# Attention evacuation lag and ACT issue order; router logits computed transposed with replicated weights and turned back on the tensor engine

A Trainium2 kernel in raw Bass, reviewed for correctness before it was run.

## The reference

~~~python
import numpy as np
import jax
import jax.numpy as jnp
def _softmax(x, axis=-1):
    return jax.nn.softmax(x, axis=axis)
def _gelu(x):
    return jax.nn.gelu(x, approximate=True)
def _silu(x):
    return jax.nn.silu(x)
def _sigmoid(x):
    return jax.nn.sigmoid(x)
def _layernorm(x, axis=-1, eps=1e-05):
    m = jnp.mean(x, axis=axis, keepdims=True)
    v = jnp.var(x, axis=axis, keepdims=True)
    return (x - m) / jnp.sqrt(v + eps)
def _scatter_add(tgt, idx, src, axis=0):
    return tgt.at[idx].add(src)
def _segment_sum(src, seg, n):
    return jax.ops.segment_sum(src, seg, n)
kernel_name = 'mk_recurrent_d2_jaxref_r8_3ecdf3'
def setup_inputs(seed: int=0):
    np.random.seed(seed)
    _w = jnp.asarray
    def _L0_attn_setup():
        import jax, jax.numpy as jnp
        import numpy as np
        from jax import lax
        H, P, N, G, K, CHUNK = (64, 64, 128, 1, 4, 32)
        D_MODEL = 256
        D_INNER = H * P
        CONV_DIM = D_INNER + 2 * G * N
        EPS = 1e-05
        def _mamba2_forward(hidden_states, in_proj_w, conv_w, conv_b, dt_bias, A_log, D_param, norm_w, out_proj_w):
            b, l, _ = hidden_states.shape
            c = l // CHUNK
            proj = hidden_states @ in_proj_w
            gate = proj[..., :D_INNER]
            hbc = proj[..., D_INNER:D_INNER + CONV_DIM]
            dt = proj[..., D_INNER + CONV_DIM:]
            xt = hbc.transpose(0, 2, 1)
            y = lax.conv_general_dilated(xt, conv_w[:, None, :], window_strides=(1,), padding=[(K - 1, 0)], feature_group_count=CONV_DIM, dimension_numbers=('NCH', 'OIH', 'NCH'))
            hbc = jax.nn.silu(y + conv_b[None, :, None]).transpose(0, 2, 1)
            per_g = D_INNER // G
            hg = hbc.reshape(b, l, G, per_g + 2 * N)
            x = hg[..., :per_g].reshape(b, l, H, P)
            Bm = hg[..., per_g:per_g + N]
            Cm = hg[..., per_g + N:]
            hpg = H // G
            Bh = jnp.repeat(Bm, hpg, axis=2)
            Ch = jnp.repeat(Cm, hpg, axis=2)
            dt = jax.nn.softplus(dt + dt_bias)
            A = -jnp.exp(A_log)
            x_c = x.reshape(b, c, CHUNK, H, P)
            B_c = Bh.reshape(b, c, CHUNK, H, N)
            C_c = Ch.reshape(b, c, CHUNK, H, N)
            dt_c = dt.reshape(b, c, CHUNK, H)
            dA = dt_c * A[None, None, None, :]
            cum = jnp.cumsum(dA, axis=2)
            diff = cum[:, :, :, None, :] - cum[:, :, None, :, :]
            i = jnp.arange(CHUNK)
            mask = i[:, None] >= i[None, :]
            decay = jnp.exp(jnp.where(mask[None, None, :, :, None], diff, -jnp.inf))
            scores = jnp.einsum('bcihn,bcjhn->bcijh', C_c, B_c) * decay * dt_c[:, :, None, :, :]
            Y_diag = jnp.einsum('bcijh,bcjhp->bcihp', scores, x_c)
            decay_states = jnp.exp(cum[:, :, -1:, :] - cum)
            states = jnp.einsum('bclh,bclhn,bclhp->bchpn', decay_states * dt_c, B_c, x_c)
            chunk_decay = jnp.exp(cum[:, :, -1, :])
            def step(prev, inp):
                st, cd = inp
                new = cd[:, :, None, None] * prev + st
                return (new, prev)
            init = jnp.zeros((b, H, P, N), hidden_states.dtype)
            _, prev_states = lax.scan(step, init, (jnp.moveaxis(states, 1, 0), jnp.moveaxis(chunk_decay, 1, 0)))
            prev_states = jnp.moveaxis(prev_states, 0, 1)
            state_decay_out = jnp.exp(cum)
            Y_off = jnp.einsum('bclhn,bchpn,bclh->bclhp', C_c, prev_states, state_decay_out)
            yh = (Y_diag + Y_off).reshape(b, l, H, P) + D_param[None, None, :, None] * x
            yr = yh.reshape(b, l, D_INNER)
            hidden = yr * jax.nn.silu(gate)
            var = jnp.mean(hidden * hidden, axis=-1, keepdims=True)
            hidden = hidden * lax.rsqrt(var + EPS) * norm_w
            return hidden @ out_proj_w
        key = jax.random.key(seed)
        ks = jax.random.split(key, 6)
        s = lambda k, shape, scale: jax.random.normal(k, shape, jnp.float32) * scale
        return {'hidden_states': s(ks[0], (2, 256, D_MODEL), 1.0), 'in_proj_w': s(ks[1], (D_MODEL, D_INNER + CONV_DIM + H), D_MODEL ** (-0.5)), 'conv_w': s(ks[2], (CONV_DIM, K), K ** (-0.5)), 'conv_b': jnp.zeros((CONV_DIM,), jnp.float32), 'dt_bias': jnp.ones((H,), jnp.float32), 'A_log': jnp.log(jnp.arange(1, H + 1, dtype=jnp.float32)), 'D_param': jnp.ones((H,), jnp.float32), 'norm_w': jnp.ones((D_INNER,), jnp.float32), 'out_proj_w': s(ks[3], (D_INNER, D_MODEL), D_INNER ** (-0.5))}
    _L0_attn_in = _L0_attn_setup()
    def _L0_ffn_setup():
        import jax, jax.numpy as jnp
        import numpy as np
        HIDDEN = 256
        INTER = 1024
        BATCH, LOCAL_SEQ = (2, 512)
        key = jax.random.key(seed)
        k1, k2, k3 = jax.random.split(key, 3)
        h_shard = jax.random.normal(k1, (BATCH, LOCAL_SEQ, HIDDEN), dtype=jnp.float32)
        w_gate_up = jax.random.normal(k2, (2 * INTER, HIDDEN), dtype=jnp.float32) * 0.02
        w_down = jax.random.normal(k3, (HIDDEN, INTER), dtype=jnp.float32) * 0.02
        return {'h_shard': h_shard, 'w_gate_up': w_gate_up, 'w_down': w_down}
    _L0_ffn_in = _L0_ffn_setup()
    def _L1_attn_setup():
        import jax, jax.numpy as jnp
        import numpy as np
        import math
        HIDDEN = 256
        NUM_HEADS = 16
        HEAD_SIZE = HIDDEN // NUM_HEADS
        BATCH = 2
        SEQ = 256
        key = jax.random.key(seed)
        k_x, k_wq, k_bq, k_wo, k_bo = jax.random.split(key, 5)
        scale_in = 1.0 / math.sqrt(HIDDEN)
        return {'x': jax.random.normal(k_x, (BATCH, SEQ, HIDDEN), dtype=jnp.float32), 'Wqkv': jax.random.normal(k_wq, (HIDDEN, 3 * HIDDEN), dtype=jnp.float32) * scale_in, 'bqkv': jax.random.normal(k_bq, (3 * HIDDEN,), dtype=jnp.float32) * 0.01, 'Wo': jax.random.normal(k_wo, (HIDDEN, HIDDEN), dtype=jnp.float32) * scale_in, 'bo': jax.random.normal(k_bo, (HIDDEN,), dtype=jnp.float32) * 0.01}
    _L1_attn_in = _L1_attn_setup()
    def _L1_ffn_setup():
        import jax, jax.numpy as jnp
        import numpy as np
        NUM_EXPERTS = 32
        TOP_K = 4
        HIDDEN = 256
        INTER = 96
        key = jax.random.key(seed)
        k1, k2, k3, k4 = jax.random.split(key, 4)
        hidden_states = jax.random.normal(k1, (4, 64, HIDDEN), dtype=jnp.float32)
        gate = jax.random.normal(k2, (HIDDEN, NUM_EXPERTS), dtype=jnp.float32) * 0.02
        gate_up_proj = jax.random.normal(k3, (NUM_EXPERTS, HIDDEN, 2 * INTER), dtype=jnp.float32) * 0.02
        down_proj = jax.random.normal(k4, (NUM_EXPERTS, INTER, HIDDEN), dtype=jnp.float32) * 0.02
        return {'hidden_states': hidden_states, 'gate': gate, 'gate_up_proj': gate_up_proj, 'down_proj': down_proj}
    _L1_ffn_in = _L1_ffn_setup()
    _d = {'L0_attn_hidden_states': _L0_attn_in['hidden_states'], 'L0_attn_in_proj_w': _L0_attn_in['in_proj_w'], 'L0_attn_conv_w': _L0_attn_in['conv_w'], 'L0_attn_conv_b': _L0_attn_in['conv_b'], 'L0_attn_dt_bias': _L0_attn_in['dt_bias'], 'L0_attn_A_log': _L0_attn_in['A_log'], 'L0_attn_D_param': _L0_attn_in['D_param'], 'L0_attn_norm_w': _L0_attn_in['norm_w'], 'L0_attn_out_proj_w': _L0_attn_in['out_proj_w'], 'L0_ffn_w_gate_up': _L0_ffn_in['w_gate_up'], 'L0_ffn_w_down': _L0_ffn_in['w_down'], 'L1_attn_Wqkv': _L1_attn_in['Wqkv'], 'L1_attn_bqkv': _L1_attn_in['bqkv'], 'L1_attn_Wo': _L1_attn_in['Wo'], 'L1_attn_bo': _L1_attn_in['bo'], 'L1_ffn_gate': _L1_ffn_in['gate'], 'L1_ffn_gate_up_proj': _L1_ffn_in['gate_up_proj'], 'L1_ffn_down_proj': _L1_ffn_in['down_proj']}
    _x0 = _d['L0_attn_hidden_states']
    _d['L0_attn_hidden_states'] = jax.random.normal(jax.random.fold_in(jax.random.key(seed), 1), (4, 512, 256), dtype=_x0.dtype)
    del _x0
    return _d
def reference(L0_attn_hidden_states, L0_attn_in_proj_w, L0_attn_conv_w, L0_attn_conv_b, L0_attn_dt_bias, L0_attn_A_log, L0_attn_D_param, L0_attn_norm_w, L0_attn_out_proj_w, L0_ffn_w_gate_up, L0_ffn_w_down, L1_attn_Wqkv, L1_attn_bqkv, L1_attn_Wo, L1_attn_bo, L1_ffn_gate, L1_ffn_gate_up_proj, L1_ffn_down_proj):
    def _L0_attn_ref(hidden_states, in_proj_w, conv_w, conv_b, dt_bias, A_log, D_param, norm_w, out_proj_w):
        import jax, jax.numpy as jnp
        import numpy as np
        from jax import lax
        H, P, N, G, K, CHUNK = (64, 64, 128, 1, 4, 32)
        D_MODEL = 256
        D_INNER = H * P
        CONV_DIM = D_INNER + 2 * G * N
        EPS = 1e-05
        def _mamba2_forward(hidden_states, in_proj_w, conv_w, conv_b, dt_bias, A_log, D_param, norm_w, out_proj_w):
            b, l, _ = hidden_states.shape
            c = l // CHUNK
            proj = hidden_states @ in_proj_w
            gate = proj[..., :D_INNER]
            hbc = proj[..., D_INNER:D_INNER + CONV_DIM]
            dt = proj[..., D_INNER + CONV_DIM:]
            xt = hbc.transpose(0, 2, 1)
            y = lax.conv_general_dilated(xt, conv_w[:, None, :], window_strides=(1,), padding=[(K - 1, 0)], feature_group_count=CONV_DIM, dimension_numbers=('NCH', 'OIH', 'NCH'))
            hbc = jax.nn.silu(y + conv_b[None, :, None]).transpose(0, 2, 1)
            per_g = D_INNER // G
            hg = hbc.reshape(b, l, G, per_g + 2 * N)
            x = hg[..., :per_g].reshape(b, l, H, P)
            Bm = hg[..., per_g:per_g + N]
            Cm = hg[..., per_g + N:]
            hpg = H // G
            Bh = jnp.repeat(Bm, hpg, axis=2)
            Ch = jnp.repeat(Cm, hpg, axis=2)
            dt = jax.nn.softplus(dt + dt_bias)
            A = -jnp.exp(A_log)
            x_c = x.reshape(b, c, CHUNK, H, P)
            B_c = Bh.reshape(b, c, CHUNK, H, N)
            C_c = Ch.reshape(b, c, CHUNK, H, N)
            dt_c = dt.reshape(b, c, CHUNK, H)
            dA = dt_c * A[None, None, None, :]
            cum = jnp.cumsum(dA, axis=2)
            diff = cum[:, :, :, None, :] - cum[:, :, None, :, :]
            i = jnp.arange(CHUNK)
            mask = i[:, None] >= i[None, :]
            decay = jnp.exp(jnp.where(mask[None, None, :, :, None], diff, -jnp.inf))
            scores = jnp.einsum('bcihn,bcjhn->bcijh', C_c, B_c) * decay * dt_c[:, :, None, :, :]
            Y_diag = jnp.einsum('bcijh,bcjhp->bcihp', scores, x_c)
            decay_states = jnp.exp(cum[:, :, -1:, :] - cum)
            states = jnp.einsum('bclh,bclhn,bclhp->bchpn', decay_states * dt_c, B_c, x_c)
            chunk_decay = jnp.exp(cum[:, :, -1, :])
            def step(prev, inp):
                st, cd = inp
                new = cd[:, :, None, None] * prev + st
                return (new, prev)
            init = jnp.zeros((b, H, P, N), hidden_states.dtype)
            _, prev_states = lax.scan(step, init, (jnp.moveaxis(states, 1, 0), jnp.moveaxis(chunk_decay, 1, 0)))
            prev_states = jnp.moveaxis(prev_states, 0, 1)
            state_decay_out = jnp.exp(cum)
            Y_off = jnp.einsum('bclhn,bchpn,bclh->bclhp', C_c, prev_states, state_decay_out)
            yh = (Y_diag + Y_off).reshape(b, l, H, P) + D_param[None, None, :, None] * x
            yr = yh.reshape(b, l, D_INNER)
            hidden = yr * jax.nn.silu(gate)
            var = jnp.mean(hidden * hidden, axis=-1, keepdims=True)
            hidden = hidden * lax.rsqrt(var + EPS) * norm_w
            return hidden @ out_proj_w
        return _mamba2_forward(hidden_states, in_proj_w, conv_w, conv_b, dt_bias, A_log, D_param, norm_w, out_proj_w)
    def _L0_ffn_ref(h_shard, w_gate_up, w_down):
        import jax, jax.numpy as jnp
        import numpy as np
        HIDDEN = 256
        INTER = 1024
        BATCH, LOCAL_SEQ = (2, 512)
        batch, local_seq, hidden = h_shard.shape
        gate_up = jnp.einsum('bsh,oh->bso', h_shard, w_gate_up)
        gate, up = jnp.split(gate_up, 2, axis=-1)
        h = jax.nn.silu(gate) * up
        out = jnp.einsum('bsi,hi->bsh', h, w_down)
        return out
    def _L1_attn_ref(x, Wqkv, bqkv, Wo, bo):
        import jax, jax.numpy as jnp
        import numpy as np
        import math
        HIDDEN = 256
        NUM_HEADS = 16
        HEAD_SIZE = HIDDEN // NUM_HEADS
        BATCH = 2
        SEQ = 256
        b, s, _ = x.shape
        kqv = x @ Wqkv + bqkv
        kqv = kqv.reshape(b, s, 3, NUM_HEADS, HEAD_SIZE)
        q = kqv[:, :, 0]
        k = kqv[:, :, 1]
        v = kqv[:, :, 2]
        scores = jnp.einsum('bsnh,btnh->bnst', k, q) / math.sqrt(HEAD_SIZE)
        ones = jnp.ones_like(scores)
        scores = jnp.triu(scores) + -10000.0 * jnp.tril(ones, k=-1)
        attn = jax.nn.softmax(scores, axis=2)
        out = jnp.einsum('bnkq,bknh->bqnh', attn, v)
        out = out.reshape(b, s, NUM_HEADS * HEAD_SIZE)
        return out @ Wo + bo
    def _L1_ffn_ref(hidden_states, gate, gate_up_proj, down_proj):
        import jax, jax.numpy as jnp
        import numpy as np
        NUM_EXPERTS = 32
        TOP_K = 4
        HIDDEN = 256
        INTER = 96
        batch_size = hidden_states.shape[0]
        x = hidden_states.reshape(-1, HIDDEN)
        num_tokens = x.shape[0]
        router_logits = jnp.einsum('TD,DE->TE', x, gate)
        routing_weights = jax.nn.softmax(router_logits.astype(jnp.float32), axis=-1)
        top_k_weights, top_k_indices = jax.lax.top_k(routing_weights, TOP_K)
        top_k_weights = top_k_weights / top_k_weights.sum(axis=-1, keepdims=True)
        top_k_weights = top_k_weights.astype(x.dtype)
        router_weights = jnp.zeros((num_tokens, NUM_EXPERTS), dtype=x.dtype)
        token_indices = jnp.broadcast_to(jnp.arange(num_tokens)[:, None], top_k_indices.shape)
        router_weights = router_weights.at[token_indices, top_k_indices].set(top_k_weights)
        gate_up = jnp.einsum('TD,EDF->TEF', x, gate_up_proj)
        g, u = jnp.split(gate_up, 2, axis=-1)
        gated = u * jax.nn.silu(g)
        next_states = jnp.einsum('TEF,EFD->TED', gated, down_proj)
        next_states = (next_states * router_weights[..., None]).sum(axis=1)
        return next_states.reshape(batch_size, -1, HIDDEN)
    x = L0_attn_hidden_states
    xn = _layernorm(x, axis=-1)
    s = _L0_attn_ref(xn, L0_attn_in_proj_w, L0_attn_conv_w, L0_attn_conv_b, L0_attn_dt_bias, L0_attn_A_log, L0_attn_D_param, L0_attn_norm_w, L0_attn_out_proj_w)
    g = _silu(_L0_ffn_ref(xn, L0_ffn_w_gate_up, L0_ffn_w_down))
    x = x + s * g
    xn = _layernorm(x, axis=-1)
    s = _L1_attn_ref(xn, L1_attn_Wqkv, L1_attn_bqkv, L1_attn_Wo, L1_attn_bo)
    g = _silu(_L1_ffn_ref(xn, L1_ffn_gate, L1_ffn_gate_up_proj, L1_ffn_down_proj))
    x = x + s * g
    return x
_drawn_inputs = setup_inputs
def setup_inputs(seed=0):
    import zlib
    import numpy as np
    out = dict(_drawn_inputs(seed))
    spreads = {'L0_attn_conv_b': (0.0, 0.8),
     'L0_attn_dt_bias': (1.0, 0.6),
     'L0_attn_D_param': (1.0, 0.6),
     'L0_attn_norm_w': (1.0, 0.6)}
    factors = {'L0_attn_conv_w': 2.689,
     'L0_attn_A_log': 8.0,
     'L0_ffn_w_gate_up': 2.809,
     'L1_attn_Wqkv': 8.0,
     'L1_attn_bqkv': 8.0,
     'L1_attn_Wo': 8.0,
     'L1_attn_bo': 200.0,
     'L1_ffn_gate': 8.0,
     'L1_ffn_gate_up_proj': 8.0,
     'L1_ffn_down_proj': 8.0}
    for name, (base, spread) in spreads.items():
        noise = np.random.default_rng([zlib.crc32(name.encode()), seed]).standard_normal(out[name].shape)
        drawn = base * np.exp(spread * noise) if base else spread * noise
        out[name] = jnp.asarray(drawn.astype(out[name].dtype))
    for name, factor in factors.items():
        out[name] = (out[name] * factor).astype(out[name].dtype)
    return out
~~~

## The kernel before

This version passed the check below.

Parts that the change does not touch are left out, as marked.

~~~python
import concourse.bass as bass
from concourse import mybir
from contextlib import ExitStack, contextmanager
F32 = mybir.dt.float32
F32R = mybir.dt.float32r
ALU = mybir.AluOpType
ACT = mybir.ActivationFunctionType
AX = mybir.AxisListType
P = 128
BATCH, SEQ, DM = 4, 512, 256
T = BATCH * SEQ
NT = T // P
KT = DM // P
CPB = SEQ // P
HEADS, HD, NS = 64, 64, 128
DI = HEADS * HD
PAIRS = HEADS // 2
DUOS = PAIRS // 2
UNITS = 2 * BATCH
EPS = 1e-5
MASKED = -3.0e38
@contextmanager
def phase_semaphores(nc, tag):
    taken = []
    def sem(name):
        taken.append(nc.alloc_semaphore(f"{tag}_{name}"))
        return taken[-1]
    yield sem
    nc.clear_and_free_semaphores(taken)
    nc.all_engine_barrier()
def split_matmuls(pe, out, w_hi, w_lo, x_hi, x_lo, seeded=False, more=False):
    n = len(w_hi)
    part = seeded or more
# ... lines 34 to 38 left out
def layernorm_phase(nc, tag, x_dram, ident, xt_hi, xt_lo):
    G = 4
    PAIRT = NT // 2
    with ExitStack() as ctx:
        sb = lambda n, s, d=F32: ctx.enter_context(nc.sbuf_tensor(f"{tag}_{n}", s, d))
# ... lines 44 to 52 left out
        pt = ctx.enter_context(nc.psum_tensor(f"{tag}_pt", [P, 4, KT, 2 * P], F32))
# ... lines 54 to 102 left out
        def _(act):
# ... lines 104 to 112 left out
            for g in range(PAIRT):
                act.wait_ge(transposed, g + 1)
                act.activation(xt_hi[:, :, g * 2 * P:(g + 1) * 2 * P], pt[:, g % 4, :, :],
                               ACT.Copy).then_inc(hi_done, 1)
                if g + 2 < PAIRT:
                    odd_tile(g + 2)
def gated_ffn_phase(nc, tag, mt, wg_dram, wu_dram, wd_dram, xt_hi, xt_lo, gate_out, router=None, residual=None):
    with ExitStack() as ctx:
        sb = lambda n, s, d=F32: ctx.enter_context(nc.sbuf_tensor(f"{tag}_{n}", s, d))
        sem = ctx.enter_context(phase_semaphores(nc, tag))
        CH = 512
        TILES = CH // P
# ... lines 125 to 128 left out
        RAW = 3
# ... lines 130 to 136 left out
        pg = ctx.enter_context(nc.psum_tensor(f"{tag}_pg", [P, 2, SEQ], F32))
        pu = ctx.enter_context(nc.psum_tensor(f"{tag}_pu", [P, 2, SEQ], F32))
        po = ctx.enter_context(nc.psum_tensor(f"{tag}_po", [P, CPB, 512], F32))
# ... lines 140 to 164 left out
        PER = len(loads) * TILES // mt
# ... lines 166 to 184 left out
        SCALE_AT, X_AT, ADD_AT, STORE_AT, S_AT = 0, 2, 4, 6, 8
        @block.sync
        def _(sp):
            def load(n):
                if n >= RAW:
                    sp.wait_ge(w_lo_done, n - RAW + 1)
                dst = w_raw[:, n % RAW, :]
                if n % PER >= 2 * KT:
# ... lines 193 to 211 left out
        def _(pe):
# ... lines 213 to 219 left out
            def hidden(b, m):
# ... lines 221 to 223 left out
                for s, (bank, used, ready) in enumerate(((pg, silu_done, gate_ready), (pu, up_used, up_ready))):
                    if isinstance(b, int) and m % TILES == 0:
                        pe.wait_ge(w_lo_done, PER * (m // TILES) + (s + 1) * KT)
                    pe.wait_ge(used, b * mt + m + 1)
                    split_matmuls(pe, bank[:, m % 2, :], [w_hi[:, s * KT + k, c] for k in range(KT)],
                                  [w_lo[:, s * KT + k, c] for k in range(KT)], xs_hi, xs_lo).then_inc(ready, 1)
            def down(b, m):
                if isinstance(b, int):
                    pe.wait_ge(w_lo_done, PER * (m // TILES) + 2 * KT + m % TILES * DM // CH + 1)
                pe.wait_ge(h_lo_done, b * mt + m + 3)
                if m == 0:
# ... lines 235 to 250 left out
        def _(act):
            def split_high(n):
                act.wait_ge(raw_in[n % RAW], 16 * (n // RAW + 1))
                act.activation(loads[n][1], w_raw[:, n % RAW, :], ACT.Copy).then_inc(w_hi_done, 1)
            def load_s(b):
                if not isinstance(b, int) or b > 0:
# ... lines 257 to 264 left out
            def batch(b):
                for m in range(mt):
# ... lines 267 to 270 left out
                    act.wait_ge(down_done, b * mt + m + 1)
                    act.activation(h_hi[:, m % 2, :], h[:, m % 2, :], ACT.Copy).then_inc(h_hi_done, 1)
                    if isinstance(b, int):
                        for n in due(m):
# ... lines 275 to 298 left out
        def _(dve):
            def split_low(n):
                dve.wait_ge(w_hi_done, n + 1)
                dve.tensor_tensor(loads[n][2], w_raw[:, n % RAW, :], loads[n][1].bitcast(F32), ALU.subtract)\
                   .then_inc(w_lo_done, 1)
            def scale(b):
                dve.wait_ge(out_used, b + 2)
# ... lines 306 to 341 left out
def dynamics_phase(nc, xt_hi, xt_lo, w_bcdt, conv_bc, dt_prm, ident, causal, b_tok, c_t, cb_m, scratch, out_acc, sq_acc):
    cum_d, ecum_d, last_d, tab_d = scratch
    with ExitStack() as ctx:
        sb = lambda n, s, d=F32: ctx.enter_context(nc.sbuf_tensor(f"dyn_{n}", s, d))
        sem = ctx.enter_context(phase_semaphores(nc, "dyn"))
        W = 3 * P
# ... lines 348 to 367 left out
        pp = [ctx.enter_context(nc.psum_tensor(f"dyn_pp{i}", [P, SEQ], F32)) for i in range(3)]
        pt = [ctx.enter_context(nc.psum_tensor(f"dyn_pt{i}", [P, SEQ], F32)) for i in range(4)]
# ... lines 370 to 378 left out
        SC_AEXP, SC_ABS, SC_EXP, SC_LN, SC_LAST, SC_ECUM, SC_WST = range(1, 8)
# ... lines 380 to 382 left out
        def _(sp):
            sp.dma_start(w_raw[:, :, :], w_bcdt.rearrange("(k p) n -> p k n", p=P)).then_inc(w_in, 16)
            sp.dma_start(cp[:, :, :], conv_bc.rearrange("(s p) n -> p s n", p=P)).then_inc(prm_in, 16)
            for rows, _ in halves:
# ... lines 387 to 403 left out
        def _(pool):
            pool.memset(keep[:, :], 1.0).then_inc(keep_done, 1)
            pool.wait_ge(keep_done, 1)
            pool.memset(chunks(keep[:, :])[:, :, 0:1], 0.0).then_inc(keep_done, 1)
            pool.memset(out_acc[:, :, :], 0.0).then_inc(zeroed, 1)
            pool.memset(sq_acc[:, :, :], 0.0).then_inc(zeroed, 1)
        @block.tensor
        def _(pe):
            pe.wait_ge(wlo, 1)
            for b in range(BATCH):
                xs = slice(b * SEQ, (b + 1) * SEQ)
                for s in range(3):
# ... lines 416 to 418 left out
                    split_matmuls(pe, pp[s][:, :], [w_hi[:, k, c] for k in range(KT)],
                                  [w_lo[:, k, c] for k in range(KT)], [xt_hi[:, k, xs] for k in range(KT)],
                                  [xt_lo[:, k, xs] for k in range(KT)]).then_inc(proj, 1)
            for b in range(BATCH):
                pe.wait_ge(bc_ready, 2 * b + 2)
# ... lines 424 to 449 left out
        def _(act):
            act.wait_ge(w_in, 16)
            act.activation(w_hi[:, :, :], w_raw[:, :, :], ACT.Copy).then_inc(whi, 1)
            act.wait_ge(prm_in, 48)
            act.activation(a_neg[:, :], dp[:, 1:2], ACT.Exp).then_inc(scal, 1)
# ... lines 455 to 483 left out
            for q in range(BATCH // 2):
                act.wait_ge(tr, q + 1)
                for i in range(2):
                    act.activation(*field(0, q, i), ACT.Copy, scale=-1.0).then_inc(ev, 1)
        @block.vector
        def _(dve):
            dve.wait_ge(whi, 1)
            dve.tensor_tensor(w_lo[:, :, :], w_raw[:, :, :], w_hi[:, :, :].bitcast(F32), ALU.subtract).then_inc(wlo, 1)
            dve.wait_ge(scal, SC_AEXP)
            dve.tensor_scalar(a_neg[:, :], a_neg[:, :], -1.0, None, ALU.mult).then_inc(vec, 1)
# ... lines 494 to 533 left out
            dve.wait_ge(vec, VEC_DA)
            dve.wait_ge(keep_done, 2)
            dve.tensor_tensor_scan(cum[:, :], keep[:, :], v[:, :], 0.0, ALU.mult, ALU.add).then_inc(vec, 1)
            dve.wait_ge(vec, VEC_CUM)
# ... lines 538 to 576 left out
def ssm_phase(nc, xt_hi, xt_lo, w_dram, wo_dram, prm_dram, ident, b_tok, c_t, cb_m, scratch, out_acc, sq_acc):
    cum_d, ecum_d, last_d, tab_d = scratch
    with ExitStack() as ctx:
        sb = lambda n, s, d=F32: ctx.enter_context(nc.sbuf_tensor(f"ssm_{n}", s, d))
        sem = ctx.enter_context(phase_semaphores(nc, "ssm"))
        pb = lambda n, w=SEQ: ctx.enter_context(nc.psum_tensor(f"ssm_{n}", [P, w], F32))
        R = 4
        L = UNITS
# ... lines 585 to 598 left out
        S = sb("S", [P, 2, CPB - 1, P])
# ... lines 600 to 622 left out
        def _(sp):
            def weights(k, j):
                if j == 0:
                    wait(sp, w_ready, 2 * k)
                    sp.dma_start(w_raw[:, :, :, :].rearrange("p e k n -> p e (k n)"),
                                 w_dram[bass.ds(2 * k, 2)].rearrange("e p n -> p e n")).then_inc(w_in, 16)
            def out_weights(k, j):
                if j == 1:
# ... lines 631 to 653 left out
        def _(pe):
            def project(k, j, s, bank, done, used, at):
# ... lines 656 to 660 left out
                split_matmuls(pe, bank[:, :], [w_hi[:, j % 2, i, c] for i in range(KT)],
                              [w_lo[:, j % 2, i, c] for i in range(KT)], [xt_hi[:, i, cols] for i in range(KT)],
                              [xt_lo[:, i, cols] for i in range(KT)]).then_inc(done, 1)
            def project_x(k, j):
                project(k, j, 0, px, x_ready, taps_done, 3 * (N(k, j) - 1))
# ... lines 666 to 719 left out
        def _(act):
            def split_high(k, j):
                if j < 2:
                    act.wait_ge(w_in, 16 * (k + 1))
                    wait(act, g_ready, UNITS * k - 1 + j)
                    act.activation(w_hi[:, j, :, :], w_raw[:, j, :, :], ACT.Copy).then_inc(w_hi_done, 1)
            def conv_first(k, j):
                n = N(k, j)
# ... lines 728 to 742 left out
            def decay(k, j, e):
                act.wait_ge(masked, N(k, j))
                act.wait_ge(tab_in[j], 16 * turn(k, j))
                for c in range(CPB):
                    t = slice(c * P, (c + 1) * P)
                    last = act.activation(cm[:, j, e, t], cm[:, j, e, t], ACT.Exp,
                                          bias=tab[:, j, 0, 2 * c + e:2 * c + e + 1])
                last.then_inc(exp_done, 1)
            def decay_first(k, j):
                decay(k, j, 0)
            def decay_second(k, j):
                decay(k, j, 1)
            def first_state(k, j):
                n = N(k, j)
                act.wait_ge(st_done, n)
                wait(act, yo_done, n - 2)
                act.activation(S[:, j % 2, 0, :], pst[:, 0:P], ACT.Copy).then_inc(s1_done, 1)
            def out_weights_high(k, j):
                if j == 6:
                    act.wait_ge(wo_scaled, 2 * (k + 1))
                    wait(act, out_done, UNITS * k)
                    act.activation(wo_hi[:, :, :], wo_raw[:, :, 0:DM], ACT.Copy).then_inc(wo_hi_done, 1)
            def h_high(k, j):
                n = N(k, j)
                act.wait_ge(h_ready, n)
                wait(act, out_done, n - 2)
                act.activation(h_hi[:, j % 2, :], h[:, j % R, :], ACT.Copy).then_inc(h_hi_done, 1)
            def squares(k, j):
                n = N(k, j)
# ... lines 772 to 778 left out
        def _(dve):
            def split_low(k, j):
                if j < 2:
                    dve.wait_ge(w_hi_done, 2 * k + j + 1)
                    dve.tensor_tensor(w_lo[:, j, :, :], w_raw[:, j, :, :], w_hi[:, j, :, :].bitcast(F32), ALU.subtract)\
                       .then_inc(w_ready, 1)
# ... lines 785 to 813 left out
            def scores(k, j):
                c = j // 2 * CPB
                for e in range(2):
                    dve.wait_ge(exp_done, 2 * N(k, j) - 1 + e)
                    last = dve.tensor_tensor(cm[:, j, e, :], cm[:, j, e, :],
                                             cb_m[:, c:c + CPB, :].rearrange("p c i -> p (c i)"), ALU.mult)
# ... lines 820 to 890 left out
def mamba_output_phase(nc, x_dram, gate_dram, out_acc, sq_acc, x1_dram):
    with ExitStack() as ctx:
        sb = lambda n, s, d=F32: ctx.enter_context(nc.sbuf_tensor(f"mo_{n}", s, d))
# ... lines 894 to 900 left out
        pv = ctx.enter_context(nc.psum_tensor("mo_pv", [P, NT], F32))
# ... lines 902 to 905 left out
        def _(sp):
# ... lines 907 to 909 left out
            for q in range(4):
                sp.wait_ge(added, 4 * (q + 1))
                sp.dma_start(ov[:, 4 * q:4 * q + 4, :], x[:, 4 * q:4 * q + 4, :]).then_inc(stored, 16)
            sp.wait_ge(stored, 64)
        @block.tensor
        def _(pe):
# ... lines 916 to 925 left out
        def _(dve):
# ... lines 927 to 937 left out
            for t in range(NT):
                dve.wait_ge(scaled, t + 1)
                dve.tensor_tensor(x[:, t, :], x[:, t, :], g[:, t, :], ALU.add).then_inc(added, 1)
def constants_phase(nc, ident, causal):
    with ExitStack() as ctx:
        ready = ctx.enter_context(phase_semaphores(nc, "const"))("ready")
        block = ctx.enter_context(nc.Block())
        @block.gpsimd
        def _(pool):
            pool.memset(ident[:, :], 0.0).then_inc(ready, 1)
            pool.memset(causal[:, :], 1.0).then_inc(ready, 1)
            pool.wait_ge(ready, 2)
# ... lines 950 to 953 left out
HN, HW = 16, 16
GROUP = 4
MASK_SCORE = 10000.0
def attention_constants_phase(nc, ident_b, block_b, head_mask, later, ones, count, floor):
    with ExitStack() as ctx:
        sem = ctx.enter_context(phase_semaphores(nc, "ac"))
        s1, s2 = sem("ready"), sem("count")
        ci = ctx.enter_context(nc.sbuf_tensor("ac_ci", [P, CPB], mybir.dt.int32))
# ... lines 962 to 986 left out
def attention_phase(nc, xt_hi, xt_lo, w_dram, b_dram, bv_dram, wo_dram, bo_dram, ident, s1_dram):
    with ExitStack() as ctx:
        sb = lambda n, s, d=F32: ctx.enter_context(nc.sbuf_tensor(f"at_{n}", s, d))
        sem = ctx.enter_context(phase_semaphores(nc, "at"))
        BF = mybir.dt.bfloat16
# ... lines 992 to 996 left out
        W = 3 * DM
        GROUPS = HN // GROUP
        UNITS = HN * CPB
# ... lines 1000 to 1004 left out
        full = sb("full", [P, 2 * KT, SEQ])
        split = sb("split", [P, 4 * KT, SEQ], F32R)
        stack = sb("stack", [P, 4, 2, SEQ], F32R)
        q_lo, q_hi, k_hi, k_lo = (split[:, KT * i:KT * (i + 1), :] for i in range(4))
        vp = sb("vp", [P, CPB, HN, 32])
        sv = sb("sv", [P, CPB, DM])
        pe_ = sb("pe_", [P, 4, SEQ])
        pt_ = sb("pt_", [P, 2, GROUP, CPB, SEQ])
        mx = sb("mx", [P, CPB, HN])
        nm = sb("nm", [P, CPB, HN])
        rs = sb("rs", [P, CPB, HN])
        em = sb("em", [P, CPB, HN])
        den = sb("den", [P, CPB, HN])
        pvs = sb("pvs", [P, 2, SEQ])
        o = sb("o", [P, CPB, DM])
        s1 = sb("s1", [P, CPB, DM])
        ot = sb("ot", [P, KT, SEQ])
        vt = sb("vt", [P, KT, SEQ])
        sc = [ctx.enter_context(nc.psum_tensor(f"at_sc{i}", [P, SEQ], F32)) for i in range(4)]
        tp = [ctx.enter_context(nc.psum_tensor(f"at_tp{i}", [P, SEQ], F32)) for i in range(3)]
        pv = ctx.enter_context(nc.psum_tensor("at_pv", [P, SEQ], F32))
        names = ("w_in prm_in w_hi_done w_lo_done bias_done pad_done qk_done full_done qk_hi_done qk_lo_done "
                 "v_done vp_done sv_done svs_done cleared score_done max_done nm_done exp_done tp_done pt_act pt_dve "
                 "pv_done pvs_done px_done em_in em_done den_done o_step ot_ready ot_act ot_dve proj_done s1_done s1_stored")
        (w_in, prm_in, w_hi_done, w_lo_done, bias_done, pad_done, qk_done, full_done, qk_hi_done, qk_lo_done,
         v_done, vp_done, sv_done, svs_done, cleared, score_done, max_done, nm_done, exp_done, tp_done, pt_act, pt_dve,
         pv_done, pvs_done, px_done, em_in, em_done, den_done, o_step, ot_ready, ot_act, ot_dve, proj_done,
         s1_done, s1_stored) = map(sem, names.split())
        stacked = [sem(f"stacked{i}") for i in range(4)]
        block = ctx.enter_context(nc.Block())
        LAG_T, LAG_PV, LAG_X = 3, 7, 13
        END = UNITS + LAG_X + 1
        SV_AT = (4, 6, 11, 13)
        def p_tile(u):
            h, i = divmod(u, CPB)
            return (pt_[:, h // GROUP % 2, h % GROUP, 0:i + 1, i * P:(i + 1) * P],
                    tp[u % 3][:, 0:(i + 1) * P].rearrange("p (j t) -> p j t", t=P))
        def taken(b, u):
            h, i = divmod(u, CPB)
            return (pt_dve, pt_act)[i // 2], b * UNITS // 2 + 2 * h + i % 2 + 1
        @block.sync
        def _(sp):
            sp.dma_start(w_raw[:, :, :], w_dram.rearrange("(k p) n -> p k n", p=P)).then_inc(w_in, 16)
            sp.dma_start(bias[:, :], b_dram).then_inc(prm_in, 16)
            sp.dma_start(bv[:, :], bv_dram.broadcast_to([P, DM])).then_inc(prm_in, 16)
            sp.dma_start(bo[:, :], bo_dram.broadcast_to([P, DM])).then_inc(prm_in, 16)
            sp.dma_start(wo[:, :, :], wo_dram.rearrange("(k p) n -> p k n", p=P)).then_inc(prm_in, 16)
            def stack_head(b, h):
                if h >= 4:
                    sp.wait_ge(score_done, b * UNITS + (h - 3) * CPB)
                g, src = h // 8, slice(h % 8 * HW, (h % 8 + 1) * HW)
                for copy, (of_q, of_k) in enumerate(((KT, 2 * KT), (0, 2 * KT), (KT, 3 * KT))):
                    row = h % 2 * 4 * HW + copy * HW
                    sp.dma_start(stack[row:row + HW, h % 4, :, :].bitcast(F32),
                                 split[src, of_q + g:of_k + g + 1:of_k - of_q, :].bitcast(F32))\
                      .then_inc(stacked[h % 4], 16)
            def store(b):
# ... lines 1062 to 1103 left out
        def _(pe):
# ... lines 1105 to 1108 left out
            def project_qk(b, m):
                wait(pe, exp_done, (b - 1) * UNITS + UNITS - 3 + m)
                split_matmuls(pe, sc[m][:, :], *operands(b, m)).then_inc(qk_done, 1)
            def project_v(b, m):
                if m == 0:
                    wait(pe, pt_act, b * UNITS // 2)
                    wait(pe, pt_dve, b * UNITS // 2)
                split_matmuls(pe, tp[m][:, :], *operands(b, 2 * KT + m)).then_inc(qk_done, 1)
            def turn_v(b, m):
                if m == 0:
# ... lines 1119 to 1139 left out
            def batch(b, more):
                pe.wait_ge(vp_done, KT * b + KT)
                def scores(u):
# ... lines 1143 to 1145 left out
                    if u >= 4:
                        pe.wait_ge(exp_done, b * UNITS + u - 3)
                    n = (i + 1) * P
                    out, t = sc[u % 4][:, 0:n], slice(i * P, (i + 1) * P)
# ... lines 1150 to 1153 left out
                def transposes(u):
                    h, i = divmod(u, CPB)
                    pe.wait_ge(exp_done, b * UNITS + u + 1)
                    if u == 0:
                        pe.wait_ge(s1_done, b + 1)
                    if u >= 3:
                        pe.wait_ge(*taken(b, u - 3))
                    for j in range(i + 1):
                        last = pe.transpose(tp[u % 3][:, j * P:(j + 1) * P], pe_[:, u % 4, j * P:(j + 1) * P], ident[:, :])
# ... lines 1163 to 1210 left out
            pe.sem_inc(s1_done, 1)
            pe.wait_ge(w_lo_done, 1)
            for q in range(10):
                next_batch(0, q)
# ... lines 1215 to 1218 left out
        def _(act):
            act.wait_ge(w_in, 16)
            act.activation(w_hi[:, :, :], w_raw[:, :, :], ACT.Copy).then_inc(w_hi_done, 1)
            act.wait_ge(bias_done, 1)
            def take(b, m):
# ... lines 1224 to 1227 left out
            def high(b, m):
                act.wait_ge(full_done, b * 2 * KT + m + 1)
                act.activation((q_hi if m < KT else k_hi)[:, m % KT, :], full[:, m, :], ACT.Copy).then_inc(qk_hi_done, 1)
            def take_v(b, m):
                act.wait_ge(qk_done, b * 4 * KT + 2 * KT + m + 1)
                act.activation(vt[:, m, :], tp[m][:, :], ACT.Copy).then_inc(v_done, 1)
            def take_later_v(b, m):
                act.wait_ge(sv_done, CPB * b + 2 * m + 2)
# ... lines 1236 to 1242 left out
                    high(b, 2 * q - 7)
                elif q < 4 * KT:
                    take_v(b, q - 3 * KT)
            def batch(b, more):
                def exps(u):
                    h, i = divmod(u, CPB)
                    act.wait_ge(nm_done, b * UNITS + u + 1)
                    if u >= 4:
                        act.wait_ge(tp_done, b * UNITS + u - 3)
                    n = (i + 1) * P
                    act.activation(pe_[:, u % 4, 0:n], sc[u % 4][:, 0:n], ACT.Exp, bias=nm[:, i, h:h + 1],
                                   accum_out=rs[:, i, h:h + 1]).then_inc(exp_done, 1)
                def evacuate(u):
                    h, i = divmod(u, CPB)
                    if i >= 2:
                        act.wait_ge(tp_done, b * UNITS + u + 1)
                        if h >= 2 * GROUP and h % GROUP == 0:
                            act.wait_ge(pv_done, b * GROUPS + h // GROUP - 1)
                        act.activation(*p_tile(u), ACT.Copy).then_inc(pt_act, 1)
                def mask_shares(g):
                    act.wait_ge(em_in, b * GROUPS + g + 1)
                    hs = slice(g * GROUP, (g + 1) * GROUP)
                    act.activation(em[:, :, hs], em[:, :, hs], ACT.Exp).then_inc(em_done, 1)
                for n in range(END):
                    if n < UNITS:
                        exps(n)
                    if n - 2 in SV_AT[1::2]:
                        take_later_v(b, SV_AT[1::2].index(n - 2))
                    if 0 <= n - LAG_T < UNITS:
                        evacuate(n - LAG_T)
                    g, r = divmod(n - LAG_PV - CPB + 2, GROUP * CPB)
                    if r == 0 and 0 < g <= GROUPS:
                        mask_shares(g - 1)
                        act.wait_ge(pv_done, b * GROUPS + g)
                        if g >= 3:
                            act.wait_ge(px_done, b * GROUPS + g - 2)
                        act.activation(pvs[:, (g - 1) % 2, :], pv[:, :], ACT.Copy).then_inc(pvs_done, 1)
                    if more and n >= UNITS:
                        next_batch(b + 1, n - UNITS)
                act.wait_ge(ot_ready, 2 * b + 1)
                act.activation(ot[:, 0, :], sc[0][:, :], ACT.Copy).then_inc(ot_act, 1)
            for q in range(10):
                next_batch(0, q)
            with act.Fori(0, BATCH - 1) as b:
                batch(b, True)
            batch(BATCH - 1, False)
        @block.vector
        def _(dve):
            dve.memset(vp[:, :, :, :], 0.0).then_inc(pad_done, 1)
            dve.wait_ge(w_hi_done, 1)
            dve.tensor_tensor(w_lo[:, :, :], w_raw[:, :, :], w_hi[:, :, :].bitcast(F32), ALU.subtract).then_inc(w_lo_done, 1)
            dve.wait_ge(prm_in, 64)
            dve.tensor_scalar(bias[:, 0:KT], bias[:, 0:KT], 0.25, None, ALU.mult).then_inc(bias_done, 1)
            dve.wait_ge(pad_done, 1)
# ... lines 1297 to 1314 left out
            def batch(b, more):
                def maxima(u):
                    h, i = divmod(u, CPB)
                    dve.wait_ge(score_done, b * UNITS + u + 1)
                    dve.reduce_max(mx[:, i, h:h + 1], sc[u % 4][:, 0:(i + 1) * P], AX.X).then_inc(max_done, 1)
                def negate(u):
                    h, i = divmod(u, CPB)
                    dve.wait_ge(max_done, b * UNITS + u + 1)
                    dve.scalar_tensor_tensor(nm[:, i, h:h + 1], mx[:, i, h:h + 1], -1.0, floor[:, i:i + 1],
                                             ALU.mult, ALU.min).then_inc(nm_done, 1)
                def evacuate(u):
                    h, i = divmod(u, CPB)
                    if i < 2:
# ... lines 1328 to 1351 left out
                for n in range(END):
                    if n < UNITS:
                        maxima(n)
                    if 0 <= n - LAG_T < UNITS:
                        evacuate(n - LAG_T)
                    if n < UNITS:
                        negate(n)
                    g, r = divmod(n + 1, GROUP * CPB)
                    if r == 0 and 0 < g <= GROUPS:
                        shares_in(g - 1)
                    g, r = divmod(n - LAG_X + 1, GROUP * CPB)
                    if r == 0 and 0 < g <= GROUPS:
                        combine(g - 1)
                    if more and n >= UNITS:
                        next_batch(b + 1, n - UNITS)
                dve.wait_ge(ot_ready, 2 * b + 2)
                dve.tensor_copy(ot[:, 1, :], sc[1][:, :]).then_inc(ot_dve, 1)
                dve.wait_ge(proj_done, b + 1)
                dve.wait_ge(s1_stored, 16 * b + 16)
                for i in range(KT):
                    last = dve.tensor_tensor(s1[:, 2 * i:2 * i + 2, :], tp[i][:, :].rearrange("p (i d) -> p i d", d=DM),
                                             bo[:, :].unsqueeze(1).broadcast_to([P, 2, DM]), ALU.add)
                last.then_inc(s1_done, 1)
            for q in range(10):
                next_batch(0, q)
            with dve.Fori(0, BATCH - 1) as b:
                batch(b, True)
            batch(BATCH - 1, False)
EXPERTS, TOPK, FW = 32, 4, 96
INTER = 1024
def router_phase(nc, xt_hi, xt_lo, wg_dram, ident, wt_dram):
    with ExitStack() as ctx:
        sb = lambda n, s, d=F32: ctx.enter_context(nc.sbuf_tensor(f"ro_{n}", s, d))
        sem = ctx.enter_context(phase_semaphores(nc, "ro"))
        wr = sb("wr", [P, KT, EXPERTS])
        w_hi, w_lo = sb("w_hi", [P, KT, EXPERTS], F32R), sb("w_lo", [P, KT, EXPERTS], F32R)
        full = [P, NT, EXPERTS]
        l, gt, eq, pre = sb("l", full), sb("gt", full), sb("eq", full), sb("pre", full)
        keep = sb("keep", full)
        m8 = sb("m8", [P, NT, 8])
        m, s, need = sb("m", [P, NT]), sb("s", [P, NT]), sb("need", [P, NT])
        wt = sb("wt", [EXPERTS, T])
        pl = ctx.enter_context(nc.psum_tensor("ro_pl", full, F32))
        pw = [ctx.enter_context(nc.psum_tensor(f"ro_pw{i}", [EXPERTS, SEQ], F32)) for i in range(4)]
        bc = lambda ap: ap.unsqueeze(2).broadcast_to([P, NT, EXPERTS])
        STEP_WT = 19
        w_in, w_hi_done, w_lo_done, logits, step, max_done, exp_done, keep_done, turned, wt_done, stored = map(
            sem, "w_in w_hi_done w_lo_done logits step max_done exp_done keep_done turned wt_done stored".split())
        block = ctx.enter_context(nc.Block())
        @block.sync
        def _(sp):
            sp.dma_start(wr[:, :, :], wg_dram.rearrange("(k p) n -> p k n", p=P)).then_inc(w_in, 16)
            sp.wait_ge(wt_done, 4)
            sp.dma_start(wt_dram, wt[:, :]).then_inc(stored, 16)
            sp.wait_ge(stored, 16)
        @block.gpsimd
        def _(pool):
            pool.memset(keep[:, :, :], 1.0).then_inc(keep_done, 1)
            pool.wait_ge(keep_done, 1)
            pool.memset(keep[:, :, 0:1], 0.0).then_inc(keep_done, 1)
        @block.tensor
        def _(pe):
            pe.wait_ge(w_lo_done, 1)
            for t in range(NT):
                ts = slice(t * P, (t + 1) * P)
                last = split_matmuls(pe, pl[:, t, :], [xt_hi[:, k, ts] for k in range(KT)], [xt_lo[:, k, ts] for k in range(KT)],
                                     [w_hi[:, k, :] for k in range(KT)], [w_lo[:, k, :] for k in range(KT)])
            last.then_inc(logits, 1)
            pe.wait_ge(step, STEP_WT)
            for t in range(NT):
                last = pe.transpose(pw[t // 4][:, (t % 4) * P:(t % 4 + 1) * P], l[:, t, :], ident[:, :])
                if t % 4 == 3:
                    last.then_inc(turned, 1)
        @block.scalar
        def _(act):
            act.wait_ge(w_in, 16)
            act.activation(w_hi[:, :, :], wr[:, :, :], ACT.Copy).then_inc(w_hi_done, 1)
            act.wait_ge(step, 2)
            act.activation(l[:, :, :], l[:, :, :], ACT.Exp).then_inc(exp_done, 1)
            for q in range(4):
                act.wait_ge(turned, q + 1)
                act.activation(wt[:, q * SEQ:(q + 1) * SEQ], pw[q][:, :], ACT.Copy).then_inc(wt_done, 1)
        @block.vector
        def _(dve):
            n = [0]
            def then(ins):
                n[0] += 1
                ins.then_inc(step, 1)
                dve.wait_ge(step, n[0])
            dve.wait_ge(w_hi_done, 1)
            dve.tensor_tensor(w_lo[:, :, :], wr[:, :, :], w_hi[:, :, :].bitcast(F32), ALU.subtract).then_inc(w_lo_done, 1)
            dve.wait_ge(logits, 1)
            then(dve.reduce_max(m[:, :], pl[:, :, :], AX.X))
            then(dve.tensor_tensor(l[:, :, :], pl[:, :, :], bc(m[:, :]), ALU.subtract))
            dve.wait_ge(exp_done, 1)
            then(dve.reduce_sum(s[:, :], l[:, :, :], AX.X))
            then(dve.reciprocal(s[:, :], s[:, :]))
            then(dve.tensor_tensor(l[:, :, :], l[:, :, :], bc(s[:, :]), ALU.mult))
            for t in range(NT):
                last = dve.max(m8[:, t, :], l[:, t, :])
            then(last)
            fourth = m8[:, :, TOPK - 1]
            then(dve.tensor_copy(m[:, :], fourth))
            then(dve.tensor_tensor(gt[:, :, :], l[:, :, :], bc(m[:, :]), ALU.is_gt))
            then(dve.tensor_tensor(eq[:, :, :], l[:, :, :], bc(m[:, :]), ALU.is_equal))
            then(dve.reduce_sum(need[:, :], gt[:, :, :], AX.X))
            then(dve.tensor_scalar(need[:, :], need[:, :], -1.0, float(TOPK), ALU.mult, ALU.add))
            dve.wait_ge(keep_done, 2)
            flat = lambda ap: ap[:, :, :].rearrange("p t e -> p (t e)")
            then(dve.tensor_tensor_scan(flat(pre), flat(keep), flat(eq), 0.0, ALU.mult, ALU.add))
# ... lines 1462 to 1469 left out
def recurrent_layers(nc, x, w_xg, w_bcdt, conv_bc, dt_prm, prm, w_out, f0_gate, f0_up, f0_down,
                     w_qkv, b_qk, b_v, w_o, b_o, w_router, f1_gate, f1_up, f1_down, out):
    dram = lambda n, s: nc.dram_tensor(n, s, F32).ap()
# ... lines 1473 to 1475 left out
    with ExitStack() as ctx:
        sb = lambda c, n, s, d=F32: c.enter_context(nc.sbuf_tensor(n, s, d))
# ... lines 1478 to 1482 left out
        with ExitStack() as mamba:
            out_acc, sq_acc = sb(mamba, "out_acc", [P, NT, DM]), sb(mamba, "sq_acc", [P, BATCH, SEQ])
            with ExitStack() as ssm:
                b_tok, c_t, cb_m = sb(ssm, "b_tok", [P, NT, NS]), sb(ssm, "c_t", [P, T]), sb(ssm, "cb_m", [P, NT, P])
                dynamics_phase(nc, xt_hi, xt_lo, w_bcdt, conv_bc, dt_prm, ident, causal, b_tok, c_t, cb_m, scratch,
                               out_acc, sq_acc)
                ssm_phase(nc, xt_hi, xt_lo, w_xg, w_out, prm, ident, b_tok, c_t, cb_m, scratch, out_acc, sq_acc)
            mamba_output_phase(nc, x, gate0, out_acc, sq_acc, x1)
        layernorm_phase(nc, "ln1", x1, ident, xt_hi, xt_lo)
        attention_phase(nc, xt_hi, xt_lo, w_qkv, b_qk, b_v, w_o, b_o, ident, s1)
        router_phase(nc, xt_hi, xt_lo, w_router, ident, w_tok)
        gated_ffn_phase(nc, "moe", EXPERTS * FW // P, f1_gate, f1_up, f1_down, xt_hi, xt_lo, out, router=(w_tok, FW),
                        residual=(x1, s1))
def kernel(**inputs):
    import numpy as np
    import concourse.bacc as bacc
    from concourse.bass_utils import run_bass_kernel_spmd
    a = {n: np.asarray(v) for n, v in inputs.items()}
    w = a["L0_attn_in_proj_w"]
    conv = np.concatenate([a["L0_attn_conv_w"], a["L0_attn_conv_b"][:, None]], 1)
    xg = np.concatenate([w[:, DI:2 * DI].reshape(KT, P, PAIRS, P), w[:, :DI].reshape(KT, P, PAIRS, P)], 3)
    w_dt = w[:, 2 * DI + 2 * NS:]
    d_rows = np.repeat(a["L0_attn_D_param"], HD)[:, None]
    gu0, gu1 = a["L0_ffn_w_gate_up"], a["L1_ffn_gate_up_proj"]
    laid = {
        "x": a["L0_attn_hidden_states"].reshape(T, DM),
        "w_xg": xg.transpose(2, 1, 0, 3).reshape(PAIRS, P, KT * 2 * P),
        "w_bcdt": np.concatenate([w[:, 2 * DI:2 * DI + 2 * NS], w_dt, w_dt], 1),
        "conv_bc": conv[DI:],
        "dt_prm": np.stack([a["L0_attn_dt_bias"], a["L0_attn_A_log"]], 1),
        "prm": np.concatenate([conv[:DI], d_rows], 1).reshape(PAIRS, P, 6),
        "w_out": np.concatenate([a["L0_attn_out_proj_w"], a["L0_attn_norm_w"][:, None]], 1).reshape(PAIRS, P, DM + 1),
        "f0_gate": gu0[:INTER].T, "f0_up": gu0[INTER:].T, "f0_down": a["L0_ffn_w_down"].T,
        "w_qkv": a["L1_attn_Wqkv"],
        "b_qk": a["L1_attn_bqkv"][:2 * DM].reshape(2 * KT, P).T, "b_v": a["L1_attn_bqkv"][2 * DM:][None],
        "w_o": a["L1_attn_Wo"], "b_o": a["L1_attn_bo"][None],
        "w_router": a["L1_ffn_gate"],
        "f1_gate": gu1[:, :, :FW].transpose(1, 0, 2).reshape(DM, EXPERTS * FW),
        "f1_up": gu1[:, :, FW:].transpose(1, 0, 2).reshape(DM, EXPERTS * FW),
        "f1_down": a["L1_ffn_down_proj"].reshape(EXPERTS * FW, DM),
    }
    nc = bacc.Bacc("TRN2", target_bir_lowering=False, num_devices=1)
    arrays, args = {}, []
    for name, v in laid.items():
        v = np.ascontiguousarray(v)
        arrays[f"in_{name}"] = v
        args.append(nc.dram_tensor(f"in_{name}", v.shape, mybir.dt.from_np(v.dtype), kind="ExternalInput").ap())
    args.append(nc.dram_tensor("result", (T, DM), F32, kind="ExternalOutput").ap())
    recurrent_layers(nc, *args)
    r = run_bass_kernel_spmd(nc, [arrays], core_ids=[0])
    return r.results[0]["result"].reshape(BATCH, SEQ, DM)
~~~

## The change

In attention, the transposes of the exponentiated scores are to be evacuated one unit later, and the scalar engine is to issue each evacuation just before the exponential that depends on the same transpose. In the router, the weights become the stationary operand, tiled four times to 128 columns. Each split product then streams 512 tokens instead of 32 experts, and the number of matmuls falls. The transposed logits are copied to SBUF, turned back into token-major form by 16 small PE transposes, and the existing softmax and top-4 code continues from there.

~~~diff
--- before.py
+++ after.py
@@ -1031,9 +1031,9 @@
          pv_done, pvs_done, px_done, em_in, em_done, den_done, o_step, ot_ready, ot_act, ot_dve, proj_done,
          s1_done, s1_stored) = map(sem, names.split())
         stacked = [sem(f"stacked{i}") for i in range(4)]
         block = ctx.enter_context(nc.Block())
-        LAG_T, LAG_PV, LAG_X = 3, 7, 13
+        LAG_T, LAG_PV, LAG_X = 4, 7, 13
         END = UNITS + LAG_X + 1
         SV_AT = (4, 6, 11, 13)
         def p_tile(u):
             h, i = divmod(u, CPB)
@@ -1263,14 +1263,14 @@
                     act.wait_ge(em_in, b * GROUPS + g + 1)
                     hs = slice(g * GROUP, (g + 1) * GROUP)
                     act.activation(em[:, :, hs], em[:, :, hs], ACT.Exp).then_inc(em_done, 1)
                 for n in range(END):
+                    if 0 <= n - LAG_T < UNITS:
+                        evacuate(n - LAG_T)
                     if n < UNITS:
                         exps(n)
                     if n - 2 in SV_AT[1::2]:
                         take_later_v(b, SV_AT[1::2].index(n - 2))
-                    if 0 <= n - LAG_T < UNITS:
-                        evacuate(n - LAG_T)
                     g, r = divmod(n - LAG_PV - CPB + 2, GROUP * CPB)
                     if r == 0 and 0 < g <= GROUPS:
                         mask_shares(g - 1)
                         act.wait_ge(pv_done, b * GROUPS + g)
@@ -1382,22 +1382,22 @@
 def router_phase(nc, xt_hi, xt_lo, wg_dram, ident, wt_dram):
     with ExitStack() as ctx:
         sb = lambda n, s, d=F32: ctx.enter_context(nc.sbuf_tensor(f"ro_{n}", s, d))
         sem = ctx.enter_context(phase_semaphores(nc, "ro"))
-        wr = sb("wr", [P, KT, EXPERTS])
-        w_hi, w_lo = sb("w_hi", [P, KT, EXPERTS], F32R), sb("w_lo", [P, KT, EXPERTS], F32R)
+        wr = sb("wr", [P, KT, P])
+        w_hi, w_lo = sb("w_hi", [P, KT, P], F32R), sb("w_lo", [P, KT, P], F32R)
         full = [P, NT, EXPERTS]
         l, gt, eq, pre = sb("l", full), sb("gt", full), sb("eq", full), sb("pre", full)
         keep = sb("keep", full)
         m8 = sb("m8", [P, NT, 8])
         m, s, need = sb("m", [P, NT]), sb("s", [P, NT]), sb("need", [P, NT])
         wt = sb("wt", [EXPERTS, T])
         pl = ctx.enter_context(nc.psum_tensor("ro_pl", full, F32))
-        pw = [ctx.enter_context(nc.psum_tensor(f"ro_pw{i}", [EXPERTS, SEQ], F32)) for i in range(4)]
+        pw = [ctx.enter_context(nc.psum_tensor(f"ro_pw{i}", [P, SEQ], F32)) for i in range(4)]
         bc = lambda ap: ap.unsqueeze(2).broadcast_to([P, NT, EXPERTS])
         STEP_WT = 19
-        w_in, w_hi_done, w_lo_done, logits, step, max_done, exp_done, keep_done, turned, wt_done, stored = map(
-            sem, "w_in w_hi_done w_lo_done logits step max_done exp_done keep_done turned wt_done stored".split())
+        w_in, w_hi_done, w_lo_done, product, taken, logits, step, max_done, exp_done, keep_done, turned, wt_done, stored = map(
+            sem, "w_in w_hi_done w_lo_done product taken logits step max_done exp_done keep_done turned wt_done stored".split())
         block = ctx.enter_context(nc.Block())
         @block.sync
         def _(sp):
             sp.dma_start(wr[:, :, :], wg_dram.rearrange("(k p) n -> p k n", p=P)).then_inc(w_in, 16)
@@ -1411,27 +1411,34 @@
             pool.memset(keep[:, :, 0:1], 0.0).then_inc(keep_done, 1)
         @block.tensor
         def _(pe):
             pe.wait_ge(w_lo_done, 1)
+            for q in range(4):
+                qs = slice(q * SEQ, (q + 1) * SEQ)
+                split_matmuls(pe, pw[q][:, :], [w_hi[:, k, :] for k in range(KT)], [w_lo[:, k, :] for k in range(KT)],
+                              [xt_hi[:, k, qs] for k in range(KT)], [xt_lo[:, k, qs] for k in range(KT)]).then_inc(product, 1)
             for t in range(NT):
-                ts = slice(t * P, (t + 1) * P)
-                last = split_matmuls(pe, pl[:, t, :], [xt_hi[:, k, ts] for k in range(KT)], [xt_lo[:, k, ts] for k in range(KT)],
-                                     [w_hi[:, k, :] for k in range(KT)], [w_lo[:, k, :] for k in range(KT)])
+                if t % 4 == 0:
+                    pe.wait_ge(taken, t // 4 + 1)
+                last = pe.transpose(pl[:, t, :], wt[:, t * P:(t + 1) * P], ident[0:EXPERTS, 0:EXPERTS])
             last.then_inc(logits, 1)
             pe.wait_ge(step, STEP_WT)
             for t in range(NT):
-                last = pe.transpose(pw[t // 4][:, (t % 4) * P:(t % 4 + 1) * P], l[:, t, :], ident[:, :])
+                last = pe.transpose(pw[t // 4][0:EXPERTS, (t % 4) * P:(t % 4 + 1) * P], l[:, t, :], ident[:, :])
                 if t % 4 == 3:
                     last.then_inc(turned, 1)
         @block.scalar
         def _(act):
             act.wait_ge(w_in, 16)
             act.activation(w_hi[:, :, :], wr[:, :, :], ACT.Copy).then_inc(w_hi_done, 1)
+            for q in range(4):
+                act.wait_ge(product, q + 1)
+                act.activation(wt[:, q * SEQ:(q + 1) * SEQ], pw[q][0:EXPERTS, :], ACT.Copy).then_inc(taken, 1)
             act.wait_ge(step, 2)
             act.activation(l[:, :, :], l[:, :, :], ACT.Exp).then_inc(exp_done, 1)
             for q in range(4):
                 act.wait_ge(turned, q + 1)
-                act.activation(wt[:, q * SEQ:(q + 1) * SEQ], pw[q][:, :], ACT.Copy).then_inc(wt_done, 1)
+                act.activation(wt[:, q * SEQ:(q + 1) * SEQ], pw[q][0:EXPERTS, :], ACT.Copy).then_inc(wt_done, 1)
         @block.vector
         def _(dve):
             n = [0]
             def then(ins):
@@ -1515,9 +1522,9 @@
         "f0_gate": gu0[:INTER].T, "f0_up": gu0[INTER:].T, "f0_down": a["L0_ffn_w_down"].T,
         "w_qkv": a["L1_attn_Wqkv"],
         "b_qk": a["L1_attn_bqkv"][:2 * DM].reshape(2 * KT, P).T, "b_v": a["L1_attn_bqkv"][2 * DM:][None],
         "w_o": a["L1_attn_Wo"], "b_o": a["L1_attn_bo"][None],
-        "w_router": a["L1_ffn_gate"],
+        "w_router": np.tile(a["L1_ffn_gate"], (1, P // EXPERTS)),
         "f1_gate": gu1[:, :, :FW].transpose(1, 0, 2).reshape(DM, EXPERTS * FW),
         "f1_up": gu1[:, :, FW:].transpose(1, 0, 2).reshape(DM, EXPERTS * FW),
         "f1_down": a["L1_ffn_down_proj"].reshape(EXPERTS * FW, DM),
     }
~~~

## The check

The check is the build for the chip, then a run in the instruction-level simulator with its race detector on. The run must end, and the outputs must be finite and agree with the reference within bounds. The ways it can end:

A. it passes
B. a data race: two accesses to the same memory (SBUF, PSUM or DRAM) that nothing orders, a PSUM bank conflict among them
C. a semaphore race: a wait that different increments can meet, or an increment or clear that is not ordered with a wait and can change what the wait sees
D. deadlock or hang: instructions wait on each other for ever, whether the build finds the cycle, the simulator stops, or the run times out
E. NaN or inf turns up in an output or on the way
F. wrong values: finite, but they differ from the reference by more than the check allows
G. a read of memory that was never written or still holds another tile's data, or an access out of bounds
H. the build refuses the kernel: no space, an operand or instruction that the hardware rules do not allow, or a check of the builder such as low-precision accumulation
I. the chip stops the program with an error

## The review, before the run

**Attention, ACT order.** The old stream was `exps(n)`, `evacuate(n-3)`, `exps(n+1)`. The new stream runs `evacuate((n+1)-4)` right before `exps(n+1)`, which is the same unit in almost the same place. Only `mask_shares`, the `pvs` copy and `next_batch` of trip n now come before that evacuation.

- `evacuate(n-4)` waits for `tp_done >= b*UNITS + n-3`. `exps(n)` waits for the same value, so the earlier position adds no new dependency.
- At n = 16g+9 ACT waits for `pv_done` of group g-1 before it evacuates 16g+6. That PV needs only units up to 16g-1, and ACT evacuates the last of them at n = 16g+3.
- The reuse guard on `pt_` (`h >= 2 * GROUP and h % GROUP == 0`) still comes first in its group.

**Attention, PE and DVE.** The PE loop is not shown. If it issues `transposes(n-LAG_T)`, trip n needs `exp_done` of unit n-4, which `scores(n)` already needs. It also needs `taken(b, n-7)`, satisfied at trip n-3 of ACT or DVE.

- DVE runs `maxima(n)`, `evacuate(n-4)`, `negate(n)`. The transpose it waits for does not depend on `negate(n)`, so there is no cycle.
- `pe_` has four slots. `exps(u)` waits for the transpose of u-4, as before.
- The three `tp` banks are guarded by `taken(b, u-3)`, which counts increments and not trips, so the lag does not enter.

**Attention, batch tail.** The last evacuation moves from trip UNITS+2 to UNITS+3, beside `next_batch(b+1, 3)`. `project_v` waits for all 32 increments per batch of `pt_act` and `pt_dve`. ACT takes V at q = 6 and 7, and PE most likely projects it at q = 4 and 5. That leaves room, though the shown text does not prove the slot.

**Router, `pw`.** Four `[P, SEQ]` tensors take one bank each and `pl` takes exactly one (16 × 32 fp32 = 2 KiB), so five of eight banks are used. PE writes `pw[q]` and increments `product`. ACT waits for `product >= q+1`, reads rows 0:32 and increments `taken`. PE writes `pw` again only after `taken >= 4` (t = 12) and `STEP_WT`, so the reuse is ordered.

**Router, `wt`.** ACT writes 512 columns per q, and PE waits for `taken >= t//4 + 1` before it reads the matching 128 columns. ACT's second write waits for `turned`. That follows `step`, which follows `logits`, which the last transpose increments. The store still waits for `wt_done >= 4`.

**Router, `pl`.** Sixteen complete transposes go to disjoint columns of one bank. Nothing accumulates across them, so a cleared written-bit does no harm. DVE reads after `logits`. PE writes `pl` while ACT reads other banks.

**Shapes.** `np.tile` gives `[256, 128]`, and the rearranged DMA fills all of `wr` `[P, KT, P]`, so no column is unwritten. The stationary operand is 128×128 and the moving operand 128×512, as in the FFN. In `pe.transpose(pl[:, t, :], wt[...], ident[0:EXPERTS, 0:EXPERTS])` the input is `[32,128]`, the identity `[32,32]` and the output `[128,32]`. All are fp32 and start at partition 0.

**Counts.** Both sides of the semaphore unpacking have 13 names in the same order. DVE's step sequence is unchanged, so `STEP_WT = 19` and `act.wait_ge(step, 2)` still hold. The chain product → taken → logits → step has no cycle.

**Numerics.** The same split products are formed with operand roles swapped. The cross terms may accumulate in another order, a rounding-level effect. The added fp32 copy and transpose use mechanisms the kernel already relies on. Logit spread is about 2.6, so a changed top-4 choice is unlikely.

**Space.** `wr`, `w_hi` and `w_lo` grow from 256 B to 1 KiB per partition each, which is small.

**Least trust.** The unseen PE loop of attention, where `LAG_T` meets `LAG_PV` and `next_batch`. If PV of one head began at trip 4h+7 ahead of the transpose of unit 4h+3, PE would wait on itself. The per-group `pv_done`, the group-sized `pt_` buffers and ACT's offset `LAG_PV + CPB - 2` point instead to PV at 16g+6 to 16g+9, well after the last transpose at 16g+3.

Chances: A 90%, B 2%, C 1%, D 3%, E 0.5%, F 1.5%, G 0.5%, H 1%, I 0.5%.

Forecast: A

## The result

The version passed the check.

## Which parts matter

Each of these was run through the same check:

- the change without its part at lines 1415 to 1418 (from `for t in range(NT):`) of the kernel before: was refused by the build ("AssertionError: matmul output free dimension mismatch: expected 128 (rhs free dimension), but got 32 /   line 1496, in recurrent_layers: router_phase(nc, xt_hi, xt_lo, w_router, ident, w_tok) /   line 1412, in router_phase: @block.tensor")
- the change without its part at lines 1422 to 1429 (from `last = pe.transpose(pw[t // 4][:, (t % 4) * P:(t % 4 + 1) * P], l[:, t`) of the kernel before: was refused by the build ("AssertionError: matmul output partition dimension mismatch: expected 32 (lhsT free dimension), but got 128 /   line 1535, in kernel: recurrent_layers(nc, *args) /   line 1497, in recurrent_layers: router_phase(nc, xt_hi, xt_lo, w_router, ident, w_tok)")

## Why

Two areas changed, and they hold for different reasons. The pass covers them together.

**Attention, ACT order.** In trip n the new code calls `evacuate(n - LAG_T)` before `exps(n)`, with `LAG_T` at 4.
- `evacuate(u)` waits for `act.wait_ge(tp_done, b * UNITS + u + 1)`. With u = n-4 that is `b*UNITS + n-3`, the value `exps(n)` asks for itself while n < UNITS.
- `transposes(u)` on PE waits for `pe.wait_ge(exp_done, b * UNITS + u + 1)`. For unit n-4 that increment lies four ACT trips earlier, so that wait asks for nothing issued later on ACT.
- With this order and a lag of 0, ACT would wait for the transpose of unit n before issuing the `exps(n)` that the transpose waits for. That is a hang by the text (not run).

Two more places on ACT keep slack. The `pv_done` wait for group g-1 falls at n = 16g+9. ACT evacuates the last unit of that group, 16g-1, at n = 16g+3. The last evacuation of a batch, unit 63, comes at trip 67, and `END` is 78.

**Router, chain of semaphores.** In code order ACT has the four `product` waits with the copies that increment `taken`, then `act.wait_ge(step, 2)`.
- PE increments `product` four times, then waits for `pe.wait_ge(taken, t // 4 + 1)`: 1, 2, 3 and 4 at t = 0, 4, 8 and 12. The last transpose increments `logits`.
- DVE starts its steps after `logits`.
- Had the copy loop stood after `act.wait_ge(step, 2)`, ACT would wait for DVE, DVE for `logits` and PE for `taken`, which only ACT can raise (not run).
- A wait of `t // 4` without the +1 would let PE read `wt` before its copy had finished (not run).

**Router, reuse of buffers.** `pw` is written a second time after all four `taken` and after `STEP_WT`. `wt` is rewritten after `turned`, which follows the transposes that read its first contents. `pl` is one 2 KiB bank and each `pw[q]` is another, so ACT's reads and PE's writes that can overlap in time lie in different banks. Each column range of `pl` receives one complete transpose. The Trainium skill, PSUM page, says that a new first matmul clears the written bits and not the data, so later transposes leave earlier columns intact.

**Router, shapes.** Here the runs with a part left out decide.
- Without lines 1415 to 1418 the old matmul streams `w_hi[:, k, :]`, now 128 wide, into `pl[:, t, :]`, which is 32 wide. The build refused it: "expected 128 (rhs free dimension), but got 32".
- Without lines 1422 to 1429 the transpose back writes all 128 rows of `pw`, while `l[:, t, :]` has 32 columns. The build refused it: "expected 32 (lhsT free dimension), but got 128".

So the swapped operand roles and the slice `pw[t // 4][0:EXPERTS, ...]` must go with the wider `wr` and `pw`. `np.tile` on the host fills the 128 columns of `wr`.

**What stays open.** Both runs stopped on a shape. By count the second range also takes in ACT's new copy loop, so the refusal hides what its absence would do. No run separates the attention edits from the router edits, and both stopped before any wait could be tested. The PE loop of attention is left out above, so its order cannot be checked here and only the pass speaks for it. How near the top-4 choice comes to a tie is not shown.

## On a chip

The separation of PSUM banks and the semaphore chain rest on the code and should carry over. The Trainium skill, "ScalarE: Activation LUTs", measures `exp` off by up to 165 ULP, and whether a near tie in the router's top 4 would fall the same way on a chip is shown by nothing here. No timing is shown either, so any gain in speed is open.

## The review in hindsight

The forecast was right. Two steps decided it. The first set the wait of the moved evacuation beside the one already in `exps(n)`: "`exps(n)` waits for the same value, so the earlier position adds no new dependency." The second followed `product` → `taken` → `logits` → `step` and found no cycle.

The shape paragraph checked the new 32-row transpose into `pl`, and the `pw` paragraph noted that ACT "reads rows 0:32". It did not work out the transpose back into `pw[t // 4][0:EXPERTS, ...]`, though one of the two refused builds turns on that slice. This is a small gap and not an error, since the printed slice is right.

Its doubt about the attention PE loop was fair: those lines are left out above, and only the pass closes it. The worked trip numbers, 16g+9 for the `pv_done` wait against 16g+3 for the last evacuation needed, agree with the code.

## What to carry to other kernels

When the stationary and moving operands of a matmul are swapped, or an operand is widened, follow the new width to every later use of the same tensors. Each of the two runs with a part left out was refused by the build over a stale shape. A build that stops on a shape says nothing about the semaphores in the part that was removed, so those still have to be counted by hand.
